# A change to a kernel

A Trainium2 kernel in raw Bass for eight cores. Each change is traced through the code before it is run; then its result is given, and at the end why.

## The inputs

From the reference program:

~~~python
kernel_name = 'mk_seq_preln_d2_jaxref_r8_445b5a'
~~~

The reference program's inputs, by name, type and shape, before any split over the cores:

~~~text
L0_attn_x: float32 [2, 2048, 128]
L0_attn_w_qkv: float32 [128, 384]
L0_attn_w_proj: float32 [128, 128]
L0_attn_b_proj: float32 [128]
L0_ffn_w_gate: float32 [352, 128]
L0_ffn_w_up: float32 [352, 128]
L0_ffn_w_down: float32 [128, 352]
L1_attn_la_wqs: float32 [16, 128, 64]
L1_attn_la_wks: float32 [16, 128, 64]
L1_attn_la_wvs: float32 [16, 128, 64]
L1_attn_la_pw: float32 [1024, 128]
L1_attn_la_pb: float32 [128]
L1_attn_la_g: float32 [128]
L1_attn_la_b: float32 [128]
L1_attn_lf_w1: float32 [128, 512]
L1_attn_lf_b1: float32 [512]
L1_attn_lf_w2: float32 [512, 128]
L1_attn_lf_b2: float32 [128]
L1_attn_lf_g: float32 [128]
L1_attn_lf_b: float32 [128]
L1_attn_sa_wqs: float32 [16, 128, 64]
L1_attn_sa_wks: float32 [16, 128, 64]
L1_attn_sa_wvs: float32 [16, 128, 64]
L1_attn_sa_pw: float32 [1024, 128]
L1_attn_sa_pb: float32 [128]
L1_attn_sa_g: float32 [128]
L1_attn_sa_b: float32 [128]
L1_attn_pf_w1: float32 [128, 512]
L1_attn_pf_b1: float32 [512]
L1_attn_pf_w2: float32 [512, 128]
L1_attn_pf_b2: float32 [128]
L1_attn_pf_g: float32 [128]
L1_attn_pf_b: float32 [128]
L1_ffn_Wqkv: float32 [6, 128, 3072]
L1_ffn_q_scale: float32 [6, 64]
L1_ffn_k_scale: float32 [6, 64]
L1_ffn_Wo: float32 [6, 1024, 128]
L1_ffn_ln_g: float32 [6, 128]
L1_ffn_ln_b: float32 [6, 128]
L1_ffn_W1: float32 [6, 128, 682]
L1_ffn_b1: float32 [6, 682]
L1_ffn_W2: float32 [6, 341, 128]
L1_ffn_b2: float32 [6, 128]
~~~

## The kernel

This version passes the check below. Parts that the changes do not touch are left out, as marked.

~~~python
from contextlib import ExitStack
import concourse.bass as bass
from concourse import mybir
from concourse.alu_op_type import AluOpType as ALU
import numpy as np
F32 = mybir.dt.float32
BF16 = mybir.dt.bfloat16
ACT = mybir.ActivationFunctionType
AX = mybir.AxisListType
P = 128
D = 128
BATCH, SEQ = 2, 2048
NCORES = 8
CPB = NCORES // BATCH
NT = SEQ // P
NTB = NT
CH = 4
NC = NT // CH
CW = CH * P
EPS = 1e-5
W32 = 32
NWIN = SEQ // W32
NTD = 6
# ... lines 24 to 28 left out
H0, HD0 = 16, 8
NPART = 3
PAIRS = ((0, 0), (0, 1), (1, 0), (1, 1), (0, 2), (2, 0))
HALF = 64
MROW = 32
HPG = 4
NG0 = H0 // HPG
QC = 512
H, HD = 16, 64
# ... lines 38 to 56 left out
class Kit:
# ... lines 58 to 61 left out
    def sb(self, name, shape, dt=F32):
        return self.ctx.enter_context(self.nc.sbuf_tensor(self.tag + name, shape, dt))
    def ps(self, name, shape, dt=F32):
        return self.ctx.enter_context(self.nc.psum_tensor(self.tag + name, shape, dt))
    def sem(self, name):
        self.sems.append(self.nc.alloc_semaphore(name=self.tag + name))
        return self.sems[-1]
# ... lines 69 to 77 left out
    for to, src in moves:
# ... lines 79 to 83 left out
        stored, loaded = k.sem("stored"), k.sem("loaded")
# ... lines 85 to 94 left out
        eps = k.sb("eps", [P, 1])
# ... lines 96 to 130 left out
def window_pass(nc, R, w, const, prefetch):
    W = W32
# ... lines 133 to 144 left out
        pS = k.ps("pS", [P, 2, 512])
# ... lines 146 to 163 left out
                nc.tensor.transpose(x_bank, R[:, t, :], const["ident"][:, :]).then_inc(x_T, 1)
# ... lines 165 to 173 left out
            def scores(t, r):
                if r == 0:
                    pe.wait_ge(t_sb, upto(t, 4))
                    pe.wait_ge(shifted, upto(t - 1))
                    pe.wait_ge(x_s, upto(min(t + 2, NT - 1)))
                    pe.wait_ge(y_sb, upto(t - 2))
                for i in range(HP):
                    for q in range(WPT):
                        lo = W * q
                        last = nc.tensor.matmul(pS[lo:lo + W, r, i * W:(i + 1) * W], qT[64 * r:64 * r + 64, i, lo:lo + W],
                                                kT[64 * r:64 * r + 64, i, lo:lo + W], start=True, stop=True,
                                                skip_group_check=True)
                if r == 1:
                    last.then_inc(scored, 1)
# ... lines 188 to 303 left out
def moments(nc, dve, st, mv, src, n=CH):
# ... lines 305 to 308 left out
        last = nc.vector.bn_aggr(mv[:, i, :], st[:, i, :])
    return last
def normalise(nc, dve, out, src, mv, sd, rs, n=CH):
# ... lines 312 to 314 left out
        last = nc.vector.tensor_scalar(out[:, i, :], src[:, i, :], mv[:, i, 0:1], rs[:, i:i + 1],
                                       ALU.subtract, ALU.mult)
    return last
def relu_pass(nc, tag, R, w, const, prefetch=(), n_chunks=NC, ch=CH, plain=None):
    AHEAD = min(3, n_chunks)
    NJ = F1 // P
    with ExitStack() as ctx:
# ... lines 322 to 334 left out
        py = k.ps("py", [P, CW])
# ... lines 336 to 357 left out
        def _(pe):
            def step(c, p):
                one = has(c - 1, n_chunks)
# ... lines 361 to 370 left out
                        last = nc.tensor.transpose(pa[:, i * P:(i + 1) * P], x1[:, c % (AHEAD + 1), i, :], const["ident"][:, :])
# ... lines 372 to 382 left out
        def _(act):
# ... lines 384 to 389 left out
            def step(c, p):
# ... lines 391 to 453 left out
def split_qkv_pass(nc, R, x, Vc, scratch, stacks, w, const, moves, fp4):
    with ExitStack() as ctx:
# ... lines 456 to 460 left out
        rest = k.sb("rest", [P, 2, CW])
        parts = k.sb("parts", [P, 2, 2, NPART, CW], BF16)
# ... lines 463 to 468 left out
        qk_ps, high, middle, split = k.sem("qk_ps"), k.sem("high"), k.sem("middle"), k.sem("split")
# ... lines 470 to 476 left out
        def first_stacks(half, r):
            cols = slice(half * SEQ // 2, (half + 1) * SEQ // 2)
            q = of_parity(scratch["q"][:, 0:HPG * HD0, cols], r)
            k2 = scratch["k"][0:HPG, :, cols].rearrange("(jj r) (a d) t -> r a d jj t", r=2, d=HD0)[r]
            lo, late = HALF * r, HALF * r + MROW + NPART
            places = [("q", q, (0, 0, 1, 1), (0, 2)), ("k", k2, (0, 1, 0, 1), (2, 0))]
            moves = []
            for name, parts_of, low, high in places:
                rows = [lo + HD0 * i for i in range(4)] + [late, late + HD0]
# ... lines 486 to 491 left out
        def _(pe):
# ... lines 493 to 496 left out
                    last = nc.tensor.transpose(pa[:, i * P:(i + 1) * P], xn[:, i, :], const["ident"][:, :])
# ... lines 498 to 501 left out
            for c in range(NC):
                pe.wait_ge(n_T, upto(c))
                pe.wait_ge(split, upto(c - 2))
# ... lines 505 to 516 left out
        def _(act):
            def first(c):
                act.wait_ge(momented, upto(c))
                nc.scalar.activation(sd[:, :], mv[:, :, 1], ACT.Sqrt, bias=const["eps"][:, 0:1]).then_inc(rooted, 1)
                act.wait_ge(n_ps, upto(c))
                act.wait_ge(v_ps, upto(c - 2))
                nc.scalar.copy(xnT[:, c % 2, :], pa[:, :]).then_inc(n_T, 1)
# ... lines 524 to 526 left out
            for c in range(NC):
                act.wait_ge(qk_ps, upto(c))
                act.wait_ge(written[c % 2], upto(c // 2 - 1, NW))
                nc.scalar.copy(parts[:, c % 2, :, 0, :], pqk[:, c % 2, :, :]).then_inc(high, 1)
# ... lines 531 to 538 left out
                if c == NC // 2:
                    for earlier in range(c):
                        parts_landed(act, earlier)
                    for to, src in first_stacks(0, 1):
                        act.dma_start(to, src).then_inc(odd_stacked, 16)
            for c in range(NC // 2, NC):
                parts_landed(act, c)
            for to, src in first_stacks(1, 1):
                act.dma_start(to, src).then_inc(odd_stacked, 16)
            act.wait_ge(fp4_in, 16 * len(fp4.moves))
# ... lines 549 to 551 left out
        def _(dve):
            nc.vector.memset(const["eps"][:, :], EPS).then_inc(eps_set, 1)
            nc.vector.memset(Vc[:, :, :, :, :], 1.0).then_inc(ones, 1)
            def norm(c):
                src = R[:, c * CH:(c + 1) * CH, :]
                dve.wait_ge(x_in[c], 16)
                moments(nc, dve, st, mv, src).then_inc(momented, 1)
                dve.wait_ge(rooted, upto(c))
                dve.wait_ge(n_ps, upto(c - 1))
                normalise(nc, dve, xn, src, mv, sd, rs).then_inc(n_sb, 1)
                dve.drain()
            norm(0)
            for c in range(NC):
# ... lines 565 to 567 left out
                dve.wait_ge(high, upto(c))
# ... lines 569 to 572 left out
                nc.vector.tensor_tensor(out=parts[:, p, :, 2, :], in0=rest[:, :, :], in1=parts[:, p, :, 1, :],
                                        op=ALU.subtract).then_inc(split, 1)
                dve.drain()
        @block.gpsimd
        def _(pool):
# ... lines 578 to 581 left out
            nc.gpsimd.memset(stacks["none"][:, :].bitcast(F32), 0.0)
            for lo in (MROW, HALF + MROW):
                pool.drain()
                nc.gpsimd.memset(stacks["q"][lo:lo + NPART].bitcast(F32), 0.0)
                pool.drain()
                nc.gpsimd.memset(stacks["k"][lo:lo + NPART].bitcast(F32), two_ones)
        @block.sync
        def _(sp):
            def load(c):
                tiles = slice(c * CH, (c + 1) * CH)
                sp.dma_start(R[:, tiles, :], x[c * CW:(c + 1) * CW, :].rearrange("(t p) f -> p t f", p=P)).then_inc(x_in[c], 16)
            load(0)
            sp.dma_start(const["ident"][:, :], const["ident_d"]).then_inc(ident_in, 16)
# ... lines 595 to 601 stand in the diff
            for to, src in fp4.moves:
                sp.dma_start(to, src).then_inc(fp4_in, 16)
            for c in range(NC):
                sp.wait_ge(split, upto(c))
                cols = slice(c * CW, (c + 1) * CW)
                sp.dma_start(scratch["q"][:, :, cols].rearrange("a p t -> p a t"),
                             parts[:, c % 2, 0, :, :]).then_inc(written[c % 2], 16)
                for a in range(NPART):
                    sp.dma_start(scratch["k"][:, a * HD0:(a + 1) * HD0, cols],
                                 parts[:, c % 2, 1, a, :]).then_inc(written[c % 2], 16)
                if c == NC // 2:
                    for earlier in range(c):
                        parts_landed(sp, earlier)
                    for to, src in first_stacks(0, 0):
                        sp.dma_start(to, src).then_inc(even_stacked, 16)
            for c in range(NC // 2, NC):
                parts_landed(sp, c)
            for to, src in first_stacks(1, 0):
                sp.dma_start(to, src).then_inc(even_stacked, 16)
            sp.wait_ge(rest_in, 16 * len(others))
            sp.wait_ge(even_stacked, 16 * 2 * len(first_stacks(0, 0)))
            sp.wait_ge(odd_stacked, 16 * 2 * len(first_stacks(0, 1)))
def full_attention_pass(nc, Vc, AO, scratch, stacks, const, fp4):
    qst, kst, vst = stacks["q"], stacks["k"], stacks["v"]
# ... lines 626 to 639 stand in the diff
        pS = k.ps("pS", [P, 4, 512])
# ... lines 641 to 781 stand in the diff
                bank_free(use)
                for qt in range(NQT):
# ... lines 784 to 873 stand in the diff
                dve.drain()
                o = bank(use).rearrange("p (a d) -> p a d", d=32)
                nc.vector.reciprocal(rs[:, :].unsqueeze(2), o[:, :, HD0:HD0 + 1])
                dve.drain()
                nc.vector.tensor_tensor(out=AO[:, n, :, :], in0=o[:, :, 0:HD0],
                                        in1=bcast(rs[:, :], HD0), op=ALU.mult).then_inc(o_out, 1)
            def round_weights():
                fp4_levels(nc, dve, fp4.ws[:, :, :], fp4.ax[:, :, :], fp4.n, fp4.buf, halved, lambda: None)
                dve.wait_ge(signed, 1)
                nc.vector.tensor_tensor(out=fp4.ws[:, :, :], in0=fp4.buf["lev"][:, :, :], in1=fp4.sg[:, :, :], op=ALU.mult)
# ... lines 884 to 889 stand in the diff
                    output(use)
def head_output_pass(nc, AO, R, w, const):
    NQ, NQT = SEQ // QC, QC // P
    with ExitStack() as ctx:
        k = Kit(nc, ctx, "ho_")
        at = k.sb("at", [P, 2, CH, D])
        aT = k.sb("aT", [P, 2, CW])
        pa, py = k.ps("pa", [P, 2, CW]), k.ps("py", [P, 2, CW])
# ... lines 898 to 905 left out
                    last = nc.tensor.transpose(pa[:, c % 2, i * P:(i + 1) * P], at[:, c % 2, i, :], const["ident"][:, :])
# ... lines 907 to 918 left out
        def _(act):
            def gather(c):
                act.wait_ge(a_ps, upto(c - 2))
                for g in range(NG0):
                    src = AO[:, g * NQ + c, :, :].rearrange("p (t j) d -> p t (j d)", j=HPG)
# ... lines 924 to 926 left out
            for c in range(NC):
# ... lines 928 to 931 left out
                nc.scalar.copy(aT[:, c % 2, :], pa[:, c % 2, :]).then_inc(a_T, 1)
        @block.vector
        def _(dve):
# ... lines 935 to 937 left out
            for c in range(NC):
                r4 = R[:, c * CH:(c + 1) * CH, :]
                dve.wait_ge(y_ps, upto(c))
                nc.vector.tensor_tensor(out=r4, in0=r4, in1=py[:, c % 2, :].rearrange("p (a n) -> p a n", n=D),
                                        op=ALU.add).then_inc(y_in, 1)
# ... lines 943 to 954 left out
        self.moves = [(self.ws[0:m, o + j * nbx:o + (j + 1) * nbx, :].rearrange("p a b -> p (a b)"), src[j * P:j * P + m, :])
                      for o, src in ((0, a["L0_ffn_w_gate"]), (3 * nbx, a["L0_ffn_w_up"]))
                      for j, m in enumerate(F_CHUNKS)]
# ... lines 958 to 961 left out
    nc.vector.tensor_reduce(bm, x, AX.X, ALU.max, apply_absolute_value=True)
# ... lines 963 to 982 left out
def fp4_pass(nc, R, fp4, const, prefetch=()):
    NBX, NBH = D // FB, F0 // FB
    FCH, ws = F_CHUNKS, fp4.ws
    with ExitStack() as ctx:
# ... lines 987 to 1007 left out
        py = k.ps("py", [P, CW])
# ... lines 1009 to 1033 left out
        def _(pe):
            def turn(c, i):
                pe.wait_ge(t_sb, upto(c, CH, i - 2 - CH + 1))
                for j, m in enumerate(FCH):
                    last = nc.tensor.transpose(pt[0:m, i % 2, j * P:(j + 1) * P], hq[:, i, j * P:j * P + m],
                                               const["ident"][:, :])
                last.then_inc(t_ps, 1)
# ... lines 1041 to 1048 left out
            def gates(c, tiles):
                pe.wait_ge(x_T, upto(c))
                for i in tiles:
                    first = c * CH + i < 2
# ... lines 1053 to 1067 left out
            for n, (m, of) in enumerate(weight_parts):
                if n >= 2:
                    pe.wait_ge(w_sb, n - 1)
                rows = of.shape[0]
                nc.tensor.transpose(pt[0:m, n % 2, 0:rows], of, const["ident"][0:rows, 0:rows]).then_inc(w_ps, 1)
# ... lines 1073 to 1087 left out
                        last = nc.tensor.transpose(pa[:, i * P:(i + 1) * P], xq[:, i, :], const["ident"][:, :])
                    last.then_inc(x_ps, 1)
        @block.scalar
        def _(act):
# ... lines 1092 to 1109 left out
            for c in range(NC + 2):
                now, one = has(c, NC), has(c - 1, NC)
# ... lines 1112 to 1146 left out
        def _(pool):
            def step(c, p):
# ... lines 1149 to 1157 left out
        def _(dve):
# ... lines 1159 to 1169 left out
            def step(c, p):
                if c >= 2 and has(c - 1, NC):
                    gated(c - 1, (0, 1))
                if has(c, NC):
                    src = R[:, c * CH:(c + 1) * CH, :]
# ... lines 1175 to 1206 left out
def row(a, n=P):
    return a.unsqueeze(0).broadcast_to([P, n])
def global_attention_stage(nc, X, fp4, a, scratch, const):
    with ExitStack() as ctx:
        k = Kit(nc, ctx, "A_")
        w = {"qkv": k.sb("qkv", [P, 3 * D]), "proj": k.sb("proj", [P, D]), "bias": k.sb("bias", [P, D])}
        AO = k.sb("AO", [P, NT, H0, HD0])
        Vc = k.sb("Vc", [P, NG0, NTB, HPG, HD0 + 1])
        moves = {"qkv": a["L0_attn_w_qkv"],
                 "others": [(w["proj"][:, :], a["L0_attn_w_proj"]), (w["bias"][:, :], row(a["L0_attn_b_proj"]))]}
        stacks = {"q": k.sb("qst", [P, 2, HPG // 2, SEQ], BF16), "k": k.sb("kst", [P, 2, HPG // 2, SEQ], BF16),
                  "v": k.sb("vst", [P, 2, NTB, HPG, 32]), "none": k.sb("none", [NPART, SEQ], BF16)}
# ... lines 1219 to 1247 left out
def across_pass(nc, E, Q, w, const, prefetch):
    NS, G = NT // 2, 4
    W = NWIN
# ... lines 1251 to 1263 left out
        pS = k.ps("pS", [P, 2, 512])
# ... lines 1265 to 1284 left out
                    last = nc.tensor.transpose(pt[:, X_BANK, i * P:(i + 1) * P], src, const["ident"][:, :])
# ... lines 1286 to 1300 left out
            def scores(s, r):
                if r == 0:
                    pe.wait_ge(t_sb, upto(s, NF))
                    pe.wait_ge(shifted, upto(s - 1))
                for i in range(HP):
                    for g in range(G):
                        last = nc.tensor.matmul(
                            pS[W32 * g:W32 * g + W32, r, i * W:(i + 1) * W], qT[64 * r:64 * r + 64, i, W32 * g:W32 * g + W32],
                            kT[64 * r:64 * r + 64, g // 2, i, W * (g % 2):W * (g % 2) + W], start=True, stop=True,
                            skip_group_check=True)
                if r == 1:
                    last.then_inc(scored, 1)
# ... lines 1313 to 1445 left out
        window_pass(nc, E, weights.w, const, prefetch=weights.feed("la", "lf") + prefetch)
# ... lines 1447 to 1449 left out
        across_pass(nc, E, Q, weights.w, const, prefetch=weights.feed("sa", "pf"))
# ... lines 1451 to 1473 left out
        moves = [(self.w1[:, :], a["L1_ffn_W1"][l]),
                 (self.w2[:, 0:2, :], w2[0:2 * P, :].rearrange("(c p) n -> p c n", p=P)),
                 (self.w2[0:JW2[2], 2, :], w2[2 * P:F2, :]),
                 (self.w2[ONE_ROW:ONE_ROW + 1, 2, :], a["L1_ffn_b2"][l:l + 1]),
                 (self.g[:, :], a["L1_ffn_ln_g"][l].unsqueeze(1)), (self.b[:, :], a["L1_ffn_ln_b"][l].unsqueeze(1))]
# ... lines 1479 to 1490 left out
def rotary_stage(nc, R, sets, tab, const):
# ... lines 1492 to 1497 left out
    W, SCALE = 2 * W32, 8.0
    with ExitStack() as ctx:
# ... lines 1500 to 1525 left out
        pS = k.ps("pS", [P, 2, 512])
# ... lines 1527 to 1534 left out
        s_ps, momented, ln_inverted, n_sb = k.sem("s_ps"), k.sem("momented"), k.sem("ln_inverted"), k.sem("n_sb")
# ... lines 1536 to 1540 left out
        turn = [("normed", 4), ("c0", 1), ("c1", 1), ("c2", 1), ("out", 3), ("c3", 1), ("down", 4), ("shift", 3), ("x", -1)]
        place = {use: i for i, (use, _) in enumerate(turn)}
# ... lines 1543 to 1545 left out
        def bank(use, t):
            return pt[:, slot(use, t) % 2, :]
# ... lines 1548 to 1589 left out
        def _(pe):
# ... lines 1591 to 1613 left out
            def scores(t, r):
                if r == 0:
                    pe.wait_ge(t_sb, upto(t, 4))
                    pe.wait_ge(k_next, upto(t - 1))
                    pe.wait_ge(shifted, upto(t - 1))
                    if has(t - 3, n_items):
                        pe.wait_ge(h_sb, upto(t - 3, NJ2))
                    for half in range(2):
                        rows = slice(64 * half, 64 * half + 64)
                        nc.tensor.matmul(pS[:, half, :], tab["spread"][rows, :],
                                         tab["mask"][rows, tile[t]:tile[t] + 1, :].broadcast_to([64, HP, W]),
                                         start=True, stop=False, skip_group_check=True)
                for i in range(HP):
                    for q in range(WPT):
                        lo = W32 * q
                        last = nc.tensor.matmul(
                            pS[lo:lo + W32, r, i * W:(i + 1) * W], qT[64 * r:64 * r + 64, i, lo:lo + W32],
                            kT[64 * r:64 * r + 64, t % 2, i, lo:lo + W], start=False, stop=True, skip_group_check=True)
                if r == 1:
                    last.then_inc(scored, 1)
# ... lines 1634 to 1667 left out
                nc.tensor.matmul(o[:, 0:64], const["ident"][:, :], mid[:, t % 4, 0:64], start=True, stop=True)
# ... lines 1669 to 1695 left out
            for t in range(n_items + 4):
                now, one, two, three, four = (has(t - i, n_items) for i in range(5))
# ... lines 1698 to 1736 left out
        def _(act):
# ... lines 1738 to 1742 left out
            def features(t, c):
# ... lines 1744 to 1746 left out
                src = bank(f"c{c}", t).rearrange("p (a n) -> p a n", n=P)
# ... lines 1748 to 1773 left out
            def exps(t):
                act.wait_ge(shifted, upto(t))
                act.wait_ge(scaled, upto(t - 1))
                nc.scalar.activation(pr[:, :], z[:, :], ACT.Exp, scale=SCALE).then_inc(exped, 1)
            def output(t):
# ... lines 1779 to 1782 left out
            def next_keys(t):
                act.wait_ge(t_sb, upto(t, 4))
                nc.scalar.activation(kT[:, (t + 1) % 2, :, 0:W32], kT[:, t % 2, :, P:P + W32], ACT.Copy,
                                     scale=tab["kfac"][:, 0:1]).then_inc(k_next, 1)
# ... lines 1787 to 1802 left out
            for t in range(n_items + 4):
                now, one, two, three, four = (has(t - i, n_items) for i in range(5))
# ... lines 1805 to 1841 left out
        def _(dve):
# ... lines 1843 to 1854 left out
            def rotate(t, c):
# ... lines 1856 to 1861 left out
                src = pj[:, c % 2, :].rearrange("p (h d) -> p h d", d=HD)
# ... lines 1863 to 1911 left out
            def fed(t):
                dve.wait_ge(f_ps, upto(t))
                nc.vector.tensor_tensor(out=R[:, tile[t], :], in0=mid[:, t % 4, :],
                                        in1=bank("down", t)[:, 0:D], op=ALU.add).then_inc(f_sb, 1)
            def row_moments(t):
                dve.wait_ge(s_ps, upto(t))
# ... lines 1918 to 1920 left out
            for t in range(-1, n_items + 4):
                now, one, two, three, four = (has(t - i, n_items) for i in range(5))
# ... lines 1923 to 1953 left out
        def _(pool):
# ... lines 1955 to 1991 left out
            for t in range(n_items + 2):
# ... lines 1993 to 2008 left out
                pool.wait_ge(added, upto(t, 4))
                pool.wait_ge(t_ps, upto(t - 1, 4))
                for c in range(4):
                    nc.gpsimd.tensor_tensor(
                        out=qn[:, c, :].rearrange("p (h d) -> p h d", d=HD),
                        in0=qc[:, c, :].rearrange("p (h d) -> p h d", d=HD),
# ... lines 2015 to 2028 stand in the diff
        tables = rotary_tables(rk)
        rotary = [RotaryWeights(nc, Kit(nc, ctx, f"D_{i}_"), a) for i in range(2)]
        Y = k.sb("Y", [P, NT, D])
        with ExitStack() as stage:
            window = WindowWeights(Kit(nc, stage, "C_"), a)
            fp4_pass(nc, X, fp4, const,
                     prefetch=window.attention("la", W32))
            add_norm_pass(nc, "n1_", X, Y, NT, False)
            window_stage(nc, Y, window, order, const,
                         table_moves(tables, a) + rotary[0].projections(0) + rotary[0].output(0) + rotary[0].feed(0))
        add_norm_pass(nc, "n2_", X, Y, NTD, True)
        rotary_stage(nc, Y, rotary, tables, const)
        add_pass(nc, X, Y)
# ... lines 2042 to 2044 left out
def host_tables(s):
# ... lines 2046 to 2048 left out
    half = np.arange(0, HD, 2, dtype=f32)
    inv_freq = (f32(1.0) / f32(10000.0) ** (half / f32(HD))).astype(f32)
    place = (first_window(s) * W32 + np.arange(NTD * P)) % SEQ
    freqs = place.astype(f32)[:, None] * inv_freq[None, :]
    base = (half.astype(np.float64) + 0.4 * HD) / (1.4 * HD)
    scale = base[None, :] ** ((p[:, None] - P // 2) / 16.0)
# ... lines 2055 to 2063 left out
    mask[:] = np.where((i < j) | (i > j + W32), -1e30, 0.0)[:, None, :]
    inner = np.ones((P, NTD))
    for t in np.flatnonzero(place[::P] == 0):
        mask[:W32, t, :W32] = -1e30
        mask[64:64 + W32, t, :W32] = -1e30
        inner[:, t] = 0.0
    shift = np.zeros((P, 3, P))
    shift[p[:-1], 0, p[1:]] = 1.0
    shift[P - 1, 1, 0] = 1.0
    shift[P - 1, 2, 0] = inner[0, 1]
    first = np.arange(P) < W32
    spread = np.where(((p % 64) < W32)[:, None], first[None, :], ~first[None, :]) * (p[:, None] % W32 == np.arange(P)[None, :] % W32)
    own = (p[:, None] % W32 == np.arange(NWIN)[None, :])
# ... lines 2077 to 2083 stand in the diff
        "c_kfac": np.tile(base ** (P / 16.0), 4).astype(f32)[:, None],
        "c_inner": inner.astype(f32),
        "c_shift": shift.astype(f32),
        "c_own64": own.astype(f32),
        "c_own32": own32.astype(f32),
    }
def kernel(**inputs):
# ... lines 2091 to 2093 left out
    weights = {n: np.ascontiguousarray(v) for n, v in inputs.items() if n != "L0_attn_x"}
    x = np.ascontiguousarray(inputs["L0_attn_x"])
# ... lines 2096 to 2106 left out
    for core in range(NCORES):
# ... lines 2108 to 2110 left out
        rows = min((NTD - 1) * P, SEQ - start)
        y[b, start + skip:start + rows] = result.results[core]["out"][skip:rows]
    return y
~~~

## The check

Each version is built for the chip and then run in the instruction-level simulator with its race detector on. The run must end, and the outputs must be finite and agree with the reference within bounds. A version can fail by a data race, a semaphore race, a deadlock, NaN or inf, wrong values, a read of memory that it has not written, or a refusal by the build. The simulator fills memory that was never written with NaN and refuses most reads of bytes that still belong to an earlier tile.

## Change 1, to the kernel above

~~~diff
--- before.py
+++ after.py
@@ -595,7 +595,7 @@
             sp.dma_start(w["qkv"][:, :], moves["qkv"]).then_inc(qkv_in, 16)
             for c in range(1, NC):
                 load(c)
-            others = [(const["identb"][:, :], const["identb_d"])] + moves["others"]
+            others = moves["others"]
             for to, src in others:
                 sp.dma_start(to, src).then_inc(rest_in, 16)
             sp.wait_ge(fp4_zeroed, 1)
@@ -626,14 +626,21 @@
     KT, NQ, NQT, NKB = NTB, SEQ // QC, QC // P, SEQ // 512
     NGRP = NG0
     STEPS = NGRP * NQ
-    NU = HPG * NQT * NKB
+    NROW = STEPS * NQT
+    PER_ROW = HPG * NKB - 2
     K = len(PAIRS) * HD0 + NPART
+    ORDER = ("S00 S01 M1 S10 S11 M0 V0 M0 E1 M1 E0 V1 M1",
+             "S00 M0 S01 M1 S10 S11 V0 M1 V1",
+             "S00 S01 M0 M1 S10 S11 V0 M0 V1",
+             "S00 S01 M0 M1 S10 S11 V0 M0 V1")
     with ExitStack() as ctx:
         k = Kit(nc, ctx, "fa_")
         pe_ = k.sb("pexp", [P, 2, HPG, QC])
+        pair_out = k.sb("pair", [P, 2, 512])
         mxb = k.sb("mxb", [P, NQT, HPG, NKB])
         mx, mr = k.sb("mx", [P, NQT, HPG]), k.sb("mr", [P, NQT, HPG])
-        mpart = k.sb("mpart", [P, NQT, HPG, NPART], BF16)
+        mpart = k.sb("mpart", [P, NQT, 32], BF16)
+        mT = k.sb("mT", [P, NQT, 32], BF16)
         oS = k.sb("oS", [P, QC])
         rs = k.sb("rs", [P, NQT * HPG])
         pM = k.ps("pM", [P, 3, 512])
@@ -641,141 +648,195 @@
         pO = k.ps("pO", [P, 512])
         stacked = [[k.sem(f"stacked{p}_{j}") for j in range(HPG)] for p in range(2)]
         v_in, max_ps, max_sb, max_done = k.sem("v_in"), k.sem("max_ps"), k.sem("max_sb"), k.sem("max_done")
-        m_split, m_ps, m_row = k.sem("m_split"), k.sem("m_ps"), k.sem("m_row")
-        s_ps, e_sb, pv_done = k.sem("s_ps"), k.sem("e_sb"), k.sem("pv_done")
+        padded, m_split, turned, m_out = k.sem("padded"), k.sem("m_split"), k.sem("turned"), k.sem("m_out")
+        m_row = [k.sem(f"m_row{qt}") for qt in range(NQT)]
+        pair_ps, pair_done, folded, pv_done = k.sem("pair_ps"), k.sem("pair_done"), k.sem("folded"), k.sem("pv_done")
         halved, signed = k.sem("halved"), k.sem("signed")
         o_sb, o_tp, o_out = k.sem("o_sb"), k.sem("o_tp"), k.sem("o_out")
         block = ctx.enter_context(nc.Block())
-        units = [(n, qt, 2 * jj + r, kb) for n in range(STEPS) for qt in range(NQT) for jj in range(HPG // 2)
-                 for kb in range(NKB) for r in (1, 0)]
-        LAST_OF_QT = (HPG - 2, NKB - 1)
-        LEAD, OUT_KT, ROW_LAG = 12, 1, 2
-        PER_HALF = 2
-        stream, opening, beside, closing = [], {}, {}, {}
-        def put(slot, use):
-            slot.append(len(stream))
-            stream.append(use)
-        first, rows_due = [], {}
-        for i, u in enumerate(units[0:NU + LEAD]):
-            put(first, ("unit",) + u)
-            qt, of_qt = divmod(i, NU // NQT)
-            if of_qt == LEAD // 2 and qt:
-                put(first, ("row", 0, qt - 1))
-        done = NU + LEAD
+        LEAD, PAIR_LEAD, PAIR_AT, TURN_LAG, OUT_KT = 20, 6, 4, 4, 1
+        order = [o.split() for o in ORDER]
+        halves = [int(tok[1]) for o in order for tok in o if tok[0] == "M"]
+        assert len(halves) == PER_ROW and halves.count(0) == PER_ROW // 2
+        def of_row(s):
+            left = {r: [(2 * jj + r, kb) for jj in range(HPG // 2) for kb in range(NKB) if (jj, kb) != (0, 0)]
+                    for r in range(2)}
+            return [(s,) + left[halves[(i - LEAD) % PER_ROW]].pop(0) for i in range(PER_ROW)]
+        units = [u for s in range(NROW) for u in of_row(s)]
+        ordinal = {u: i for i, u in enumerate(units)}
+        program = []
+        done = 0
+        def put_unit():
+            nonlocal done
+            if done < len(units):
+                program.append(("unit",) + units[done])
+                done += 1
+        def put_pair(s):
+            if s < NROW:
+                program.append(("pair", s))
+        put_pair(0)
+        while done < NQT * PER_ROW + LEAD:
+            if done % PER_ROW == PAIR_AT and done // PER_ROW + 1 < PAIR_LEAD:
+                put_pair(done // PER_ROW + 1)
+            put_unit()
         for n in range(STEPS):
             for kt in range(KT):
-                for use in rows_due.pop((n, kt), []):
-                    put(opening.setdefault((n, kt), []), use)
-                for hp in range(2):
-                    slot = beside.setdefault((n, kt, hp), [])
-                    for u in units[done:done + PER_HALF]:
-                        put(slot, ("unit",) + u)
-                        if u[2:] == LAST_OF_QT:
-                            rows_due.setdefault((n, kt + ROW_LAG), []).append(("row", u[0], u[1]))
-                    done += PER_HALF
+                for tok in order[kt % 4]:
+                    if tok[0] == "S":
+                        program.append(("score", n, kt, int(tok[1]), int(tok[2])))
+                    elif tok[0] == "V" and (n or kt):
+                        program.append(("times_v",) + ((n, kt - 1) if kt else (n - 1, KT - 1)) + (int(tok[1]),))
+                    elif tok == "E1":
+                        put_pair(n * NQT + kt // 4 + PAIR_LEAD)
+                    elif tok[0] == "M":
+                        put_unit()
                 if kt == OUT_KT and n:
-                    put(closing.setdefault((n, kt), []), ("output", n - 1))
-        last = []
-        put(last, ("output", STEPS - 1))
-        assert done >= len(units) and not rows_due
+                    program.append(("output", n - 1))
+        program += [("times_v", STEPS - 1, KT - 1, hp) for hp in range(2)] + [("output", STEPS - 1)]
+        assert done == len(units)
+        stream = [use for use in program if use[0] in ("unit", "output")]
         index = {use: i for i, use in enumerate(stream)}
-        ordinal = {u: i for i, u in enumerate(units)}
-        def pair(hp):
-            return slice(2 * hp, 2 * hp + 2)
+        pairs = [use for use in program if use[0] == "pair" or (use[0] == "score" and use[4] == 1)]
+        place = {("exp",) + use[1:4] if use[0] == "score" else use: i for i, use in enumerate(pairs)}
         def bank(use):
             return pM[:, index[use] % 3, :]
+        def pair_banks(i):
+            return slice(2 * (i % 2), 2 * (i % 2) + 2)
         def stack(j):
             lo = HALF * (j % 2)
             return slice(lo, lo + K)
         def max_rows(j):
             lo = HALF * (j % 2) + MROW
             return slice(lo, lo + NPART)
-        def load(eng, gi, heads):
-            par = gi % 2
-            for j in heads:
+        def stack_moves(gi):
+            par, moves = gi % 2, []
+            for j in range(HPG):
                 h, lo, jj = gi * HPG + j, HALF * (j % 2), j // 2
                 late = lo + MROW + NPART
                 q = scratch["q"][:, h * HD0:(h + 1) * HD0, :]
                 k2 = scratch["k"][h].rearrange("(a d) t -> a d t", d=HD0)
                 k = scratch["k"][h:h + 1]
-                moves = [(qst[lo:lo + 16, par, jj, :], q[0:1].broadcast_to([2, HD0, SEQ])),
-                         (qst[lo + 16:lo + 32, par, jj, :], q[1:2].broadcast_to([2, HD0, SEQ])),
-                         (qst[late:late + HD0, par, jj, :], q[0]),
-                         (qst[late + HD0:late + 2 * HD0, par, jj, :], q[2]),
-                         (kst[lo:lo + 32, par, jj, :], k[:, 0:2 * HD0, :].broadcast_to([2, 2 * HD0, SEQ])),
-                         (kst[late:late + HD0, par, jj, :], k2[2]),
-                         (kst[late + HD0:late + 2 * HD0, par, jj, :], k2[0])]
+                of_head = [(qst[lo:lo + 16, par, jj, :], q[0:1].broadcast_to([2, HD0, SEQ])),
+                           (qst[lo + 16:lo + 32, par, jj, :], q[1:2].broadcast_to([2, HD0, SEQ])),
+                           (qst[late:late + HD0, par, jj, :], q[0]),
+                           (qst[late + HD0:late + 2 * HD0, par, jj, :], q[2]),
+                           (kst[lo:lo + 32, par, jj, :], k[:, 0:2 * HD0, :].broadcast_to([2, 2 * HD0, SEQ])),
+                           (kst[late:late + HD0, par, jj, :], k2[2]),
+                           (kst[late + HD0:late + 2 * HD0, par, jj, :], k2[0])]
                 if gi >= 2:
-                    moves.append((qst[max_rows(j), par, jj, :], stacks["none"][0:NPART, :]))
-                assert len(moves) == N_MOVES + (gi >= 2)
-                for to, src in moves:
-                    eng.dma_start(to, src).then_inc(stacked[par][j], 16)
+                    of_head.append((qst[max_rows(j), par, jj, :], stacks["none"][0:NPART, :]))
+                assert len(of_head) == N_MOVES + (gi >= 2)
+                moves += [(j, to, src) for to, src in of_head]
+            return moves
         N_MOVES = 7
         def loaded(gi):
             return 16 * {1: N_MOVES, 2: N_MOVES + 1, 3: 2 * N_MOVES + 1}[gi]
         @block.sync
         def _(sp):
-            load(sp, 1, range(HPG))
-            for gi in range(2, NGRP):
-                sp.wait_ge(o_out, (gi - 1) * NQ)
-                load(sp, gi, range(HPG))
+            def load(gi, moves):
+                for j, to, src in moves:
+                    sp.dma_start(to, src).then_inc(stacked[gi % 2][j], 16)
+            def rows(s):
+                n, qt = divmod(s, NQT)
+                sp.wait_ge(turned, s + 1)
+                sp.dma_start(scratch["rows"][s], mT[:, qt, :]).then_inc(m_out, 16)
+                sp.wait_ge(m_out, 16 * (s + 1))
+                parts = scratch["rows"][s].rearrange("(g c) q -> c g q", g=4)
+                q0 = n % NQ * QC + qt * P
+                for r in range(2):
+                    for jj in range(HPG // 2):
+                        c = (2 * jj + r) * NPART
+                        sp.dma_start(qst[max_rows(r), n // NQ % 2, jj, q0:q0 + P].rearrange("c (g q) -> c g q", g=4),
+                                     parts[c:c + NPART]).then_inc(m_row[qt], 16)
+            load(1, stack_moves(1))
+            FIRST_ROW, OVER = NQT + 2, 8
+            for s in range(NROW):
+                rows(s)
+                gi, piece = divmod(s - FIRST_ROW, NQ * NQT)
+                gi += 2
+                if 2 <= gi < NGRP and piece < OVER:
+                    if piece == 0:
+                        sp.wait_ge(o_out, (gi - 1) * NQ)
+                    moves = stack_moves(gi)
+                    size = len(moves) // OVER
+                    load(gi, moves[piece * size:(piece + 1) * size])
         @block.gpsimd
         def _(pool):
             def take(gi):
                 nc.gpsimd.tensor_copy(vst[:, gi % 2, :, :, 0:HD0 + 1], Vc[:, gi, :, :, :]).then_inc(v_in, 1)
-            def split(n, qt):
-                pool.wait_ge(max_done, n * NQT + qt + 1)
-                pool.wait_ge(m_ps, max(n * NQT + qt + 1 - NQT, 0))
+            def split(s):
+                qt = s % NQT
+                pool.wait_ge(max_done, s + 1)
+                pool.wait_ge(turned, max(s + 1 - NQT, 0))
                 high, rest = mx[:, qt, :], mr[:, qt, :]
+                parts = mpart[:, qt, 0:HPG * NPART].rearrange("p (j i) -> p j i", i=NPART)
                 for i in range(NPART):
-                    last = nc.gpsimd.tensor_copy(mpart[:, qt, :, i], high)
+                    last = nc.gpsimd.tensor_copy(parts[:, :, i], high)
                     if i + 1 < NPART:
                         pool.drain()
-                        nc.gpsimd.tensor_tensor(out=rest, in0=high, in1=mpart[:, qt, :, i], op=ALU.subtract)
+                        nc.gpsimd.tensor_tensor(out=rest, in0=high, in1=parts[:, :, i], op=ALU.subtract)
                         pool.drain()
                         high = rest
                 last.then_inc(m_split, 1)
+            def fold(s):
+                pool.wait_ge(pair_done, place["pair", s] + 1)
+                half = 512 // 2
+                while half:
+                    to = pair_out[:, :, 0:half] if half > 1 else mxb[:, s % NQT, 0:2, 0:1]
+                    last = nc.gpsimd.tensor_tensor(out=to, in0=pair_out[:, :, 0:half], in1=pair_out[:, :, half:2 * half],
+                                                   op=ALU.max)
+                    if half > 1:
+                        pool.drain()
+                    half //= 2
+                last.then_inc(folded, 1)
+            nc.gpsimd.memset(mpart[:, :, :], 0.0)
+            pool.drain()
             take(0)
             take(1)
-            for n in range(STEPS):
+            fold(0)
+            for s in range(NROW):
+                split(s)
+                if s + 1 < NROW:
+                    fold(s + 1)
+                n, qt = divmod(s, NQT)
                 gi = n // NQ
-                if n % NQ == 2 and 2 <= gi + 1 < NGRP:
-                    pool.wait_ge(o_out, gi * NQ)
+                if n % NQ == 2 and qt == 0 and 2 <= gi + 1 < NGRP:
+                    pool.wait_ge(o_out, (gi - 1) * NQ + NQ)
                     take(gi + 1)
-                for qt in range(NQT):
-                    split(n, qt)
             pool.wait_ge(halved, 1)
             nc.gpsimd.tensor_tensor(out=fp4.sg[:, :, :], in0=fp4.sg[:, :, :], in1=bcast(fp4.buf["hs"][:, :], FB),
                                     op=ALU.mult).then_inc(signed, 1)
         @block.tensor
         def _(pe):
+            seen = set()
             def bank_free(use):
                 if index[use] < 3:
                     return
                 what, *of = stream[index[use] - 3]
                 if what == "unit":
                     pe.wait_ge(max_sb, ordinal[tuple(of)] + 1)
-                elif what == "row":
-                    pe.wait_ge(m_row, of[0] * NQT + of[1] + 1)
                 else:
                     pe.wait_ge(o_out, of[0] + 1)
+            def product(to, s, j, kb):
+                n, qt = divmod(s, NQT)
+                gi, q0 = n // NQ, n % NQ * QC + qt * P
+                if gi and (gi, j) not in seen:
+                    seen.add((gi, j))
+                    pe.wait_ge(stacked[gi % 2][j], loaded(gi))
+                rows = stack(j)
+                return nc.tensor.matmul(to, qst[rows, gi % 2, j // 2, q0:q0 + P],
+                                        kst[rows, gi % 2, j // 2, kb * 512:(kb + 1) * 512], start=True, stop=True)
             def max_unit(use):
-                _, n, qt, j, kb = use
-                gi, q0 = n // NQ, n % NQ * QC + qt * P
-                if gi and (n % NQ, qt, kb) == (0, 0, 0):
-                    pe.wait_ge(stacked[gi % 2][j], loaded(gi))
                 bank_free(use)
-                rows = stack(j)
-                nc.tensor.matmul(bank(use), qst[rows, gi % 2, j // 2, q0:q0 + P],
-                                 kst[rows, gi % 2, j // 2, kb * 512:(kb + 1) * 512], start=True, stop=True).then_inc(max_ps, 1)
-            def max_row(use):
-                _, n, qt = use
-                pe.wait_ge(m_split, n * NQT + qt + 1)
-                bank_free(use)
-                for j in range(HPG):
-                    last = nc.tensor.matmul(bank(use)[max_rows(j), j // 2 * P:(j // 2 + 1) * P], mpart[:, qt, j, :],
-                                            const["identb"][:, :], start=True, stop=True)
-                last.then_inc(m_ps, 1)
+                product(bank(use), *use[1:]).then_inc(max_ps, 1)
+            def pair_free(i):
+                pe.wait_ge(pair_done, max(i - 1, 0))
+            def max_pair(use):
+                i = place[use]
+                pair_free(i)
+                for j in (1, 0):
+                    last = product(pS[:, 2 * (i % 2) + j, :], use[1], j, 0)
+                last.then_inc(pair_ps, 1)
             def turn_output(use):
                 n = use[1]
                 pe.wait_ge(o_sb, n + 1)
@@ -784,90 +845,78 @@
                     last = nc.tensor.transpose(bank(use)[:, qt * P:(qt + 1) * P], oS[:, qt * P:(qt + 1) * P],
                                                const["ident"][:, :])
                 last.then_inc(o_tp, 1)
-            def through_bank(i):
-                {"unit": max_unit, "row": max_row, "output": turn_output}[stream[i][0]](stream[i])
-            def scores(n, kt, hp):
+            def score(use):
+                _, n, kt, hp, r = use
                 par, q0 = n // NQ % 2, n % NQ * QC
-                slot = beside[n, kt, hp]
-                if kt == 0 and hp == 0:
-                    pe.wait_ge(m_row, (n + 1) * NQT)
-                pe.wait_ge(e_sb, max((n * KT + kt) * 2 + (hp - 1), 0))
-                for r in range(2):
-                    rows = stack(r)
-                    last = nc.tensor.matmul(pS[:, 2 * hp + r, :], kst[rows, par, hp, kt * P:(kt + 1) * P],
-                                            qst[rows, par, hp, q0:q0 + QC], start=True, stop=True)
-                    if r == 1:
-                        last.then_inc(s_ps, 1)
-                    for i in slot[r:r + 1]:
-                        through_bank(i)
-            def times_v(n, kt, hp):
+                i = place["exp", n, kt, hp]
+                if (kt, hp, r) == (0, 0, 0):
+                    for qt in range(NQT):
+                        pe.wait_ge(m_row[qt], 16 * HPG * (n + 1))
+                if r == 0:
+                    pair_free(i)
+                rows = stack(r)
+                last = nc.tensor.matmul(pS[:, 2 * (i % 2) + r, :], kst[rows, par, hp, kt * P:(kt + 1) * P],
+                                        qst[rows, par, hp, q0:q0 + QC], start=True, stop=True)
+                if r == 1:
+                    last.then_inc(pair_ps, 1)
+            def times_v(use):
+                _, n, kt, hp = use
                 if kt == 0 and hp == 0:
                     pe.wait_ge(v_in, n // NQ + 1)
                     pe.wait_ge(o_sb, n)
-                pe.wait_ge(e_sb, (n * KT + kt) * 2 + (hp + 1))
+                pe.wait_ge(pair_done, place["exp", n, kt, hp] + 1)
                 for j in (2 * hp, 2 * hp + 1):
                     last = nc.tensor.matmul(pO[32 * j:32 * j + 32, :], vst[:, n // NQ % 2, kt, j, :], pe_[:, kt % 2, j, :],
                                             start=(kt == 0), stop=(kt == KT - 1))
                 if hp == 1:
                     last.then_inc(pv_done, 1)
-            for i in first:
-                through_bank(i)
-            for n in range(STEPS):
-                for kt in range(KT):
-                    for i in opening.get((n, kt), []):
-                        through_bank(i)
-                    scores(n, kt, 0)
-                    scores(n, kt, 1)
-                    for hp in range(2):
-                        if kt:
-                            times_v(n, kt - 1, hp)
-                        elif n:
-                            times_v(n - 1, KT - 1, hp)
-                    for i in closing.get((n, kt), []):
-                        through_bank(i)
-            for hp in range(2):
-                times_v(STEPS - 1, KT - 1, hp)
-            for i in last:
-                through_bank(i)
+            step = {"unit": max_unit, "pair": max_pair, "output": turn_output, "score": score, "times_v": times_v}
+            for use in program:
+                step[use[0]](use)
         @block.scalar
         def _(act):
-            def rows(slot):
-                for i in slot:
-                    if stream[i][0] == "row":
-                        _, n, qt = stream[i]
-                        q0 = n % NQ * QC + qt * P
-                        act.wait_ge(m_ps, n * NQT + qt + 1)
-                        for r in range(2):
-                            last = nc.scalar.copy(qst[max_rows(r), n // NQ % 2, :, q0:q0 + P],
-                                                  bank(stream[i])[max_rows(r), 0:HPG // 2 * P].rearrange("p (j q) -> p j q", q=P))
-                        last.then_inc(m_row, 1)
             def output(n):
                 act.wait_ge(pv_done, (n + 1) * KT)
                 act.wait_ge(o_tp, n)
                 nc.scalar.copy(oS[:, :], pO[:, :]).then_inc(o_sb, 1)
+            def copy_pair(i, s):
+                act.wait_ge(pair_ps, i + 1)
+                act.wait_ge(folded, s)
+                nc.scalar.copy(pair_out[:, :, :], pS[:, pair_banks(i), :]).then_inc(pair_done, 1)
+            def exps(i, n, kt, hp):
+                act.wait_ge(pair_ps, i + 1)
+                act.wait_ge(pv_done, max(n * KT + (kt - 1), 0))
+                nc.scalar.activation(pe_[:, kt % 2, 2 * hp:2 * hp + 2, :], pS[:, pair_banks(i), :],
+                                     ACT.Exp, scale=float(HD0) ** -0.5).then_inc(pair_done, 1)
             nc.scalar.preload_act_table_set(EXP_SET)
-            rows(first)
-            for n in range(STEPS):
-                for kt in range(KT):
-                    rows(opening.get((n, kt), []))
-                    for hp in range(2):
-                        act.wait_ge(s_ps, (n * KT + kt) * 2 + (hp + 1))
-                        act.wait_ge(pv_done, max(n * KT + (kt - 1), 0))
-                        nc.scalar.activation(pe_[:, kt % 2, 2 * hp:2 * hp + 2, :], pS[:, pair(hp), :],
-                                             ACT.Exp, scale=float(HD0) ** -0.5).then_inc(e_sb, 1)
-                    if n and kt == 0:
+            for i, use in enumerate(pairs):
+                if use[0] == "pair":
+                    copy_pair(i, use[1])
+                else:
+                    _, n, kt, hp, _ = use
+                    exps(i, n, kt, hp)
+                    if n and (kt, hp) == (0, 1):
                         output(n - 1)
             output(STEPS - 1)
         @block.vector
         def _(dve):
             def maximum(use):
-                _, n, qt, j, kb = use
-                dve.wait_ge(max_ps, ordinal[n, qt, j, kb] + 1)
+                _, s, j, kb = use
+                n, qt = divmod(s, NQT)
+                i = ordinal[s, j, kb]
+                dve.wait_ge(max_ps, i + 1)
                 nc.vector.tensor_reduce(mxb[:, qt, j, kb:kb + 1], bank(use), AX.X, ALU.max).then_inc(max_sb, 1)
-                if (j, kb) == LAST_OF_QT:
+                if i % PER_ROW == PER_ROW - 1:
                     dve.drain()
-                    dve.wait_ge(m_split, max(n * NQT + qt + 1 - NQT, 0))
+                    dve.wait_ge(folded, s + 1)
+                    dve.wait_ge(m_split, max(s + 1 - NQT, 0))
                     nc.vector.tensor_reduce(mx[:, qt, :], mxb[:, qt, :, :], AX.X, ALU.max).then_inc(max_done, 1)
+                if i % PER_ROW == TURN_LAG - 1 and s:
+                    turn(s - 1)
+            def turn(s):
+                dve.wait_ge(m_split, s + 1)
+                dve.wait_ge(m_out, 16 * max(s + 1 - NQT, 0))
+                nc.vector.transpose(mT[:, s % NQT, :], mpart[:, s % NQT, :]).then_inc(turned, 1)
             def output(use):
                 n = use[1]
                 dve.wait_ge(o_tp, n + 1)
@@ -884,6 +933,8 @@
             for use in stream:
                 if use[0] == "unit":
                     maximum(use)
+                    if use == ("unit",) + units[-1]:
+                        turn(NROW - 1)
                 elif use[0] == "output":
                     if use[1] == STEPS - 1:
                         round_weights()
@@ -2015,14 +2066,15 @@
                         in1=bcast(rc[:, 8 * c:8 * c + 8], HD), op=ALU.mult).then_inc(normed, 1)
 def preln_program(nc, a, out):
     parts = {"q": nc.dram_tensor("q_parts", (NPART, P, SEQ), BF16).ap(),
-             "k": nc.dram_tensor("k_parts", (H0, NPART * HD0, SEQ), BF16).ap()}
+             "k": nc.dram_tensor("k_parts", (H0, NPART * HD0, SEQ), BF16).ap(),
+             "rows": nc.dram_tensor("max_rows", (H0 // HPG * NT, P, W32), BF16).ap()}
     order = nc.dram_tensor("reorder", (SEQ, D), F32).ap()
     with ExitStack() as ctx:
         k = Kit(nc, ctx, "")
         stored = k.sem("stored")
         X = k.sb("X", [P, NT, D])
-        const = {"ident": k.sb("ident", [P, P]), "identb": k.sb("identb", [P, P], BF16), "eps": k.sb("eps", [P, 1]),
-                 "ident_d": a["c_ident"], "identb_d": a["c_identb"]}
+        const = {"ident": k.sb("ident", [P, P]), "eps": k.sb("eps", [P, 1]),
+                 "ident_d": a["c_ident"]}
         fp4 = Fp4Weights(k, a)
         global_attention_stage(nc, X, fp4, a, parts, const)
         rk = Kit(nc, ctx, "T_")
@@ -2077,7 +2129,6 @@
     own32 = (p[:, None] % 32 == np.arange(32)[None, :])
     return {
         "c_ident": np.eye(P, dtype=f32),
-        "c_identb": np.eye(P).astype(bf16),
         "c_rot": rot.astype(f32),
         "c_mask": mask.astype(bf16),
         "c_spread": spread.astype(bf16),
~~~

### Trace

1. The diff, in order.
- `split_qkv_pass`: `others` loses the `identb` load, so `rest_in` has one load fewer.
- Constants: `NROW`, `PER_ROW` and `ORDER` replace `NU`.
- Buffers: `pair_out` [P,2,512] and `mT` are new, and `mpart` becomes [P,NQT,32] bf16.
- Semaphores: `padded`, `turned`, `m_out`, four `m_row`, `pair_ps`, `pair_done` and `folded` come in; `m_ps`, `s_ps` and `e_sb` go.
- The schedule becomes one `program` list. The pM banks carry units and outputs, and the pS bank pairs carry scores and "pair" products.
- SP: `rows(s)` bounces maxima through DRAM `scratch["rows"]`, and the stack loads of groups 2 and 3 are cut into 8 pieces between rows.
- Pool: `fold` is new and `split` writes a packed layout.
- PE: `max_pair`, `score` and `times_v` change, and the row matmul goes.
- ACT: `copy_pair` is new and the row copy into qst goes.
- DVE: `turn` does a 32x32 transpose.
- `preln_program` and `host_tables`: the DRAM tensor `max_rows` is added and `identb` is removed.

2. Counts. HPG=4, NQ=2048/512=4, NQT=4, NKB=4, NGRP=4, so STEPS=16, NROW=64 and PER_ROW=4*4-2=14. The M tokens in `ORDER` number 5+3+3+3=14. The M0 tokens number 2+1+2+2=7, which is half, so the assert holds. The units number 64*14=896. The prelude issues 4*14+20=76, the loop offers 16*4*14=896 slots, and `put_unit` stops at `len(units)`. `assert done == len(units)` closes this.

3. Layout of the maxima. Does the transpose put each part in the right qst row? `split` stores head j, part i in column 3j+i. Vector transposes are independent 32x32 blocks, so mT[32g+c, q] = mpart[32g+q, c]. `rearrange("(g c) q -> c g q", g=4)` with `c = (2 * jj + r) * NPART` picks three rows of shape [3,4,32]. The destination `"c (g q) -> c g q"` has the same shape and keeps its partitions in dim 0. Columns 12 to 31 come from `nc.gpsimd.memset(mpart[:, :, :], 0.0)`, before the drain and the first `m_split`. DRAM `max_rows` has 4*16=64 entries, for s=0..63. The layout closes.

4. Fold. The last `pair_out` halves are 256, 128, ..., 1. With half=1, `to` is `mxb[:, s % NQT, 0:2, 0:1]`, the kb=0 maxima of heads 0 and 1. The units leave out (jj,kb)=(0,0), which is j=0,1 at kb=0, so all 16 mxb entries are written. Row s reads them after `dve.wait_ge(folded, s + 1)`. The overwrite by fold(s+4) follows split(s+3), hence `max_done >= s+4`. Pool drains stand between the halves. This closes.

5. Does the prelude run? Pairs 0 to 5 are issued, pair s+1 at unit 14s+4. Pair 5 stands at unit 60. Its ACT copy waits `folded >= 5`; fold(4) follows split(3), which needs `max_done >= 4`, reached after unit 55. Pair 6 (n=0, kt=0) needs fold(5), behind split(4), which needs units through 69; 76 are already issued. split(4) waits `turned >= 1`, given after unit 14+3=17. No cycle here.

6. pS reuse. `pair_free(i)` waits `pair_done >= i-1`, meaning entries 0..i-2 are read, and the banks alternate on i%2. ACT walks the same `pairs` list in order with one `pair_done` each. `times_v` waits `place["exp",...] + 1`. This closes.

7. `m_row`. Each row adds 4 DMAs * 16 = 64 to `m_row[qt]`, and PE waits `16 * HPG * (n + 1)`. Can row 4 add to `m_row[0]` before PE's wait for 64 has passed? turn(4) comes after unit 5*14+3=73, below 76, so nothing of step 0 is needed for it. `rows(4)` can issue its four DMAs with no wait on row 0's four. The Trainium skill, in "DMA: Bandwidth & Descriptors", says DMA completion is not FIFO per issuing engine and that two DMAs in flight on one semaphore can meet a wait early. SP's waits on `m_out` between rows cover other DMAs. This remains a possible semaphore race; row 0's copies were issued several rows earlier, and each later row waits out a DMA round trip, so in time it is unlikely to bite.

8. The SP queue, by hand. `load(1, ...)` first, then s=0..63: `rows(s)`, then `gi, piece = divmod(s - FIRST_ROW, NQ * NQT)` and `gi += 2`, with FIRST_ROW = NQT+2 = 6 and divisor 16.
- s=0: divmod(-6,16) = (-1,10), gi=1, skipped by `2 <= gi`.
- s=5: (-1,15), gi=1, skipped.
- s=6: (0,0), gi=2, piece=0. The condition `2 <= gi < NGRP and piece < OVER` holds, and SP runs `sp.wait_ge(o_out, (gi - 1) * NQ)`, a wait for o_out >= 4.
- s=22 would be gi=3 with a wait for 8, and s=38 gives gi=4, skipped.

9. Can o_out reach 4 while SP stands at s=6? `o_out` rises once per `output(n)` on DVE, so 4 needs outputs 0 to 3. `output(3)` is placed in the program at n=4, kt=1, after all scores of steps 1, 2 and 3. The first score of step 1 runs `pe.wait_ge(m_row[qt], 16 * HPG * (n + 1))` for every qt, which is 128 each. Rows 0 to 6 are issued by then: `m_row[0]`, `[1]` and `[2]` get rows 0+4, 1+5 and 2+6 = 128 each. `m_row[3]` gets only row 3 = 64. Its second 64 comes from `rows(7)`, which SP issues only after the wait at s=6.

10. Is there another way out? The `m_row` increments stand only in `rows`, on SP. PE executes `program` in order, so `score` (1,0,0,0) blocks everything behind it, `("output", 0)` at n=1, kt=1 included. `o_out` is then still 0. SP waits for 4, PE waits for `m_row[3]` >= 128, and neither can move. The cycle does not depend on timing: output 3 needs step 1's scores, those need row 7, and row 7 stands behind output 3. Even if PE stopped earlier, the cycle would stay.

11. Was step 9's threshold the right one for the data? Group 2 overwrites parity 0 of qst, which group 0 (steps 0 to 3) reads, so waiting for four outputs is the right guard. Its place is early: group 0's rows are 0 to 15, and the wait stands after row 6, in the middle of the group it waits for. The old code issued these loads from SP too, but ACT wrote the max rows, so SP's wait could hold up none of the rows of the group it waits for. That closes the comparison: the fault comes from moving the rows onto SP.

12. Remaining places. The pool's `take(2)` at n=6 waits o_out >= 4 at row 24 and lies behind the stop. DVE's `turn` waits `m_out >= 16*(s-3)`, met by SP's earlier rows. Other uses of `identb` would stand in left-out lines; none is printed. `pair_out` adds 4 KiB per partition and the SBUF total cannot be formed. `padded` is unused.

13. Weighing. The wait at s=6 against row 7 is a cycle on every schedule, reached at the start of step 1. The shared `m_row` of step 7 comes slightly earlier but is only possible, and depends on how DMA completions on one queue are ordered. The forecast is a deadlock: SP on `o_out`, PE on `m_row[3]`.

Verdict before the run: it deadlocks (chance of passing: 3 in 100).

### Result

The version was refused by the build.

~~~text
AssertionError: tensor_tensor on nc.gpsimd: max with in0 dt.float32, in1 dt.float32 and out dt.float32 has no Pool-engine datapath: with a floating-point out the Pool engine runs only pow, or add, subtract and mult on floating-point inputs (neuron-cc: NCC_IBIR766 "the Pool engine only supports pow/add/subtract/mult for float TensorTensor", or NCC_IXCG966 / NCC_IXCG083 when in0 is a 32- or 64-bit integer); use nc.vector.tensor_tensor
  line 1272, in global_attention_stage: full_attention_pass(nc, Vc, AO, scratch, stacks, const, fp4)
  line 763, in full_attention_pass: @block.gpsimd
  line 796, in _: fold(0)
  line 786, in fold: last = nc.gpsimd.tensor_tensor(out=to, in0=pair_out[:, :, 0:half], in1=pair_out[:, :, half:2 * half],
~~~

## Trying a fix

No step of the trace found this refusal; step 4 accepted the fold. The message says the Pool engine has no datapath for `max` with float32 inputs and output. `fold(0)` reaches `nc.gpsimd.tensor_tensor` with `op=ALU.max` on `pair_out`, an F32 tile, so every fold is illegal. The change added `fold` to the Pool block. The repair needs an engine that can take the maximum: VectorE, reducing `pair_out` into the same two `mxb` entries. Fold s+1 goes right after row s's maximum; any later, `copy_pair` of pair 6 would wait for fold 5 while PE stands before unit 83. Two faults remain behind it. Steps 8 to 10: `gi += 2` places group 2's wait at row 6; `gi += 1` makes that row 22. Step 7: `m_row[qt]` takes row s+4's increments unordered against row s's.

~~~diff
--- before.py
+++ after.py
@@ -744,4 +744,5 @@
                 parts = scratch["rows"][s].rearrange("(g c) q -> c g q", g=4)
                 q0 = n % NQ * QC + qt * P
+                sp.wait_ge(m_row[qt], 16 * HPG * n)
                 for r in range(2):
                     for jj in range(HPG // 2):
@@ -754,5 +755,5 @@
                 rows(s)
                 gi, piece = divmod(s - FIRST_ROW, NQ * NQT)
-                gi += 2
+                gi += 1
                 if 2 <= gi < NGRP and piece < OVER:
                     if piece == 0:
@@ -779,24 +780,10 @@
                         high = rest
                 last.then_inc(m_split, 1)
-            def fold(s):
-                pool.wait_ge(pair_done, place["pair", s] + 1)
-                half = 512 // 2
-                while half:
-                    to = pair_out[:, :, 0:half] if half > 1 else mxb[:, s % NQT, 0:2, 0:1]
-                    last = nc.gpsimd.tensor_tensor(out=to, in0=pair_out[:, :, 0:half], in1=pair_out[:, :, half:2 * half],
-                                                   op=ALU.max)
-                    if half > 1:
-                        pool.drain()
-                    half //= 2
-                last.then_inc(folded, 1)
             nc.gpsimd.memset(mpart[:, :, :], 0.0)
             pool.drain()
             take(0)
             take(1)
-            fold(0)
             for s in range(NROW):
                 split(s)
-                if s + 1 < NROW:
-                    fold(s + 1)
                 n, qt = divmod(s, NQT)
                 gi = n // NQ
@@ -901,4 +888,8 @@
         @block.vector
         def _(dve):
+            def fold(s):
+                dve.wait_ge(pair_done, place["pair", s] + 1)
+                nc.vector.tensor_reduce(mxb[:, s % NQT, 0:2, 0], pair_out[:, :, :], AX.X, ALU.max).then_inc(folded, 1)
+            fold(0)
             def maximum(use):
                 _, s, j, kb = use
@@ -912,4 +903,6 @@
                     dve.wait_ge(m_split, max(s + 1 - NQT, 0))
                     nc.vector.tensor_reduce(mx[:, qt, :], mxb[:, qt, :, :], AX.X, ALU.max).then_inc(max_done, 1)
+                    if s + 1 < NROW:
+                        fold(s + 1)
                 if i % PER_ROW == TURN_LAG - 1 and s:
                     turn(s - 1)
~~~

The float maximum now runs on VectorE. Pair s+1 is issued before row s's last unit, so the fold cannot hold a unit that its copy needs. Group 2's loads follow rows 22 to 29 and group 3's rows 38 to 45; outputs 3 and 7 need only rows through 19 and 35, and pairs 32 and 48 come later. The new wait orders `m_row`. The risks are the SBUF total, the untested `transpose` and the left-out uses of `identb`. Chance of passing: 71 in 100.

The patched version passed the check.

The run confirms that the patched version builds and passes in the simulator; it says nothing of a chip. The patch cures the refusal but gives up the Pool fold: VectorE now takes that maximum, and waits for ScalarE's copy directly where it had waited for the Pool's fold. No run tested the `gi += 1` and `m_row` hunks alone. The cause's "any later" is false: fold 5 could follow any unit through 82; only waiting for unit 83 closes that cycle.

## Why change 1 failed

The rule comes from the build's message: a Pool `tensor_tensor` with a floating-point output may only raise to a power, add, subtract or multiply. Before the change these lines were safe because every maximum of scores was a `nc.vector.tensor_reduce`, and the Pool block of this pass only copied, subtracted and multiplied. The check stands at construction, so no schedule or semaphore plays a part.

On a chip. The build refuses this version, so no program exists and nothing reaches a chip.

The trace in hindsight. Step 4 went wrong. It checked the fold's halves, slots and drains and ended "This closes", without asking whether `op=ALU.max` on float32 is legal for `nc.gpsimd`. The code gave a cue: the printed Pool calls of `tensor_tensor` from before the change use `ALU.subtract` or `ALU.mult`, and maxima are taken on `nc.vector`. Step 13 then ranked only run-time faults, though a refusal precedes them all.

The deadlock of steps 8 to 10 recounts correctly, but no run showed it. In the patched version group 2's wait for 4 comes at s=22, after rows 16 to 19, which output 3 needs. Group 3's wait for 8 comes at s=38, after rows 32 to 35.

Step 7's shared semaphore was not shown by a run either. Its weighing by likely timing does not settle it, because row 4's increments were ordered neither after PE's wait nor after row 0's. In the patched version SP waits for `16 * HPG * n` on `m_row[qt]` before it issues a row's copies, so they are ordered after the increments that PE's earlier wait counted.

To carry over. When a change adds an elementwise instruction on the Pool engine, check its ALU operation and operand dtypes for legality before tracing any schedule; a float32 `tensor_tensor` with max is refused there.
